# A change to a kernel

A Trainium2 kernel in raw Bass. Each change is traced through the code before it is run; then its result is given, and at the end why.

## The inputs

From the reference program:

~~~python
kernel_name = 'mk_prb_d1_jaxref_r4_553093'
_drawn_inputs = setup_inputs
def setup_inputs(seed: int=0):
    np.random.seed(seed)
    _w = jnp.asarray
    def _L0_attn_setup():
        import jax, jax.numpy as jnp
        import numpy as np
        B, N, D_IN, D_OUT, H = (2, 512, 256, 256, 16)
        HEAD_DIM = D_OUT // H
        key = jax.random.key(seed)
        ks = jax.random.split(key, 8)
        s = 0.02
        return {'x': jax.random.normal(ks[0], (B, N, D_IN), dtype=jnp.float32), 'Wq': jax.random.normal(ks[1], (D_IN, D_OUT), dtype=jnp.float32) * s, 'Wk': jax.random.normal(ks[2], (D_IN, D_OUT), dtype=jnp.float32) * s, 'Wv': jax.random.normal(ks[3], (D_IN, D_OUT), dtype=jnp.float32) * s, 'Wo': jax.random.normal(ks[4], (D_OUT, D_OUT), dtype=jnp.float32) * s, 'bo': jnp.zeros((D_OUT,), dtype=jnp.float32), 'w': jax.random.uniform(ks[5], (H,), dtype=jnp.float32), 'v': jax.random.uniform(ks[6], (H,), dtype=jnp.float32)}
    _L0_attn_in = _L0_attn_setup()
    def _L0_ffn_setup():
        import jax, jax.numpy as jnp
        import numpy as np
        E = 8
        TOPK = 2
        SCALE = 2.0
        key = jax.random.key(seed)
        ks = jax.random.split(key, 12)
        B, S, D, F, R = (2, 128, 256, 1024, 16)
        w = lambda k, shp: jax.random.normal(k, shp, dtype=jnp.float32) * 0.02
        return {'hidden_states': jax.random.normal(ks[0], (B, S, D), dtype=jnp.float32), 'gate_w': w(ks[1], (E, D)), 'w_gate': w(ks[2], (F, D)), 'w_up': w(ks[3], (F, D)), 'w_down': w(ks[4], (D, F)), 'A1': w(ks[5], (E, R, D)), 'B1': w(ks[6], (E, F, R)), 'A3': w(ks[7], (E, R, D)), 'B3': w(ks[8], (E, F, R)), 'A2': w(ks[9], (E, R, F)), 'B2': w(ks[10], (E, D, R))}
    _L0_ffn_in = _L0_ffn_setup()
    _d = {'L0_attn_x': _L0_attn_in['x'], 'L0_attn_Wq': _L0_attn_in['Wq'], 'L0_attn_Wk': _L0_attn_in['Wk'], 'L0_attn_Wv': _L0_attn_in['Wv'], 'L0_attn_Wo': _L0_attn_in['Wo'], 'L0_attn_bo': _L0_attn_in['bo'], 'L0_attn_w': _L0_attn_in['w'], 'L0_attn_v': _L0_attn_in['v'], 'L0_ffn_gate_w': _L0_ffn_in['gate_w'], 'L0_ffn_w_gate': _L0_ffn_in['w_gate'], 'L0_ffn_w_up': _L0_ffn_in['w_up'], 'L0_ffn_w_down': _L0_ffn_in['w_down'], 'L0_ffn_A1': _L0_ffn_in['A1'], 'L0_ffn_B1': _L0_ffn_in['B1'], 'L0_ffn_A3': _L0_ffn_in['A3'], 'L0_ffn_B3': _L0_ffn_in['B3'], 'L0_ffn_A2': _L0_ffn_in['A2'], 'L0_ffn_B2': _L0_ffn_in['B2']}
    _x0 = _d['L0_attn_x']
    _d['L0_attn_x'] = jax.random.normal(jax.random.fold_in(jax.random.key(seed), 1), (4, 2048, 256), dtype=_x0.dtype)
    del _x0
    return _d
def setup_inputs(seed=0):
    import zlib
    import numpy as np
    out = dict(_drawn_inputs(seed))
    spreads = {'L0_attn_bo': (0.0, 2.0)}
    factors = {'L0_attn_Wq': 8.0,
     'L0_attn_Wk': 8.0,
     'L0_attn_Wv': 8.0,
     'L0_attn_Wo': 8.0,
     'L0_attn_w': 8.0,
     'L0_attn_v': 8.0,
     'L0_ffn_gate_w': 8.0,
     'L0_ffn_A1': 8.0,
     'L0_ffn_B1': 8.0,
     'L0_ffn_A3': 8.0,
     'L0_ffn_B3': 8.0,
     'L0_ffn_A2': 8.0,
     'L0_ffn_B2': 8.0}
    for name, (base, spread) in spreads.items():
        noise = np.random.default_rng([zlib.crc32(name.encode()), seed]).standard_normal(out[name].shape)
        drawn = base * np.exp(spread * noise) if base else spread * noise
        out[name] = jnp.asarray(drawn.astype(out[name].dtype))
    for name, factor in factors.items():
        out[name] = (out[name] * factor).astype(out[name].dtype)
    return out
~~~

## The kernel

This version passes the check below. Parts that the changes do not touch are left out, as marked.

~~~python
import concourse.bass as bass
from concourse import mybir
from contextlib import ExitStack
F32 = mybir.dt.float32
BF16 = mybir.dt.bfloat16
F16 = mybir.dt.float16
U32 = mybir.dt.uint32
ALU = mybir.AluOpType
ACT = mybir.ActivationFunctionType
P = 128
B, N, D = 4, 2048, 256
H, HD = 16, 16
F, E, R = 1024, 8, 16
ER = E * R
EPS = 1e-5
LORA_SCALE = 2.0
DT = D // P
FT = F // P
G = 512
GT = G // P
GB = N // G
TT = B * N // P
UW = 2 * ER + E
YW = D + ER
NP = 3
QK_STORES = 2 * DT * NP
def ffn_and_projections(nc, x, wq, wk, wv, bo, x_cols, wg, wu, b1, b3, wda, b2, q_parts, k_parts, y_dram, v_all, ident):
    ctx = ExitStack()
    with ctx:
        def sb(name, shape, dt=F32):
            return ctx.enter_context(nc.sbuf_tensor(name, shape, dt))
        def sem(name):
            return ctx.enter_context(nc.semaphore(name))
# ... lines 34 to 67 left out
        ps = ctx.enter_context(nc.psum_tensor("ps", [P, 8, G], F32))
        weights_in, bo_in, ident_in = sem("weights_in"), sem("bo_in"), sem("ident_in")
        consts = sem("consts")
# ... lines 71 to 89 left out
        scaled = sem("scaled")
# ... lines 91 to 95 left out
        NJ = len(jobs)
# ... lines 97 to 104 left out
        def _(sp):
            def group(g, b, gb):
                sp.wait_ge(xn_done, g + 1)
                sp.dma_start(x_sb[:], x[bass.ds(b, 1), bass.ds(gb * G, G), :].rearrange("a (t p) d -> p (a t) d", p=P)).then_inc(x_in, 16)
            def stores(g, b, gb):
                for m in range(2 * DT):
                    sp.wait_ge(parts_done, g * (2 * DT) + m + 1)
                    dst = (q_parts if m < DT else k_parts)
                    for a in range(NP):
                        hh = H // DT
                        sp.dma_start(dst[(m % DT) * hh:(m % DT + 1) * hh, bass.ds(b, 1), a, :, bass.ds(gb * G, G)].rearrange("h a d t -> h (a d) t"),
                                     parts[:, m, a, :]).then_inc(qk_stored, 16)
                sp.wait_ge(y_done, g + 1)
                sp.dma_start(y_dram[bass.ds(b, 1), bass.ds(gb * G, G), :].rearrange("a (t p) d -> p (a t) d", p=P), y_sb[:]).then_inc(y_stored, 16)
            sp.dma_start(bo_sb[:], bo.rearrange("(a n) -> a n", a=1).to_broadcast([P, D])).then_inc(bo_in, 16)
            with sp.Fori(0, B) as b:
                with sp.Fori(0, GB) as gb:
                    g = b * GB + gb
                    group(g, b, gb)
                    stores(g, b, gb)
            sp.wait_ge(qk_stored, 16 * QK_STORES * B * GB + 16)
            sp.wait_ge(y_stored, 16 * B * GB + 16)
        @block.gpsimd
        def _(pool):
            nc.gpsimd.memset(ident[:], 0.0).then_inc(ident_step, 1)
            pool.wait_ge(ident_step, 1)
            nc.gpsimd.affine_select(out=ident[:], in_=ident[:], compare_op=ALU.not_equal, fill=1.0, base=0,
                                    pattern=[[-1, P]], channel_multiplier=1).then_inc(consts, 1)
            nc.gpsimd.iota(expert_of[:], pattern=[[0, 2], [1, E], [0, R]], base=0, channel_multiplier=0,
                           allow_small_or_imprecise_dtypes=True).then_inc(consts, 1)
            nc.gpsimd.memset(eps_col[:], EPS).then_inc(consts, 1)
            for free, n in ((xn_done, 1), (y_stored, 16), (qk_stored, 16)):
                pool.sem_inc(free, n)
        @block.scalar
        def _(act_e):
            for dst, src in weight_loads:
                act_e.dma_start(dst, src).then_inc(weights_in, 16)
            act_e.wait_ge(consts, 3)
            with act_e.Fori(0, B * GB) as g:
                act_e.wait_ge(stats_done, g + 1)
                nc.scalar.activation(std[:], mean_var[:, :, 1], ACT.Sqrt, bias=eps_col[:]).then_inc(std_done, 1)
                for t in range(DT):
                    act_e.wait_ge(xT_psum, g * DT + t + 1)
                    nc.scalar.activation(xnT[:, t, :], ps[:, t, :], ACT.Copy).then_inc(xT_done, 1)
                for t in range(2):
                    act_e.wait_ge(v_psum, g * 2 + t + 1)
                    nc.scalar.activation(v_all[:, bass.ds(g * GT + 2 * t, 2), :].rearrange("p t d -> p (t d)"), ps[:, t, :], ACT.Copy).then_inc(v_done, 1)
                for t in range(GT):
                    act_e.wait_ge(u_psum, g * GT + t + 1)
                    nc.scalar.activation(u_sb[:, t, :], ps[:, (6 + t) % 8, 0:UW], ACT.Copy).then_inc(u_done, 1)
                act_e.wait_ge(dl_done, g + 1)
                nc.scalar.activation(edl[:], dlogit[:], ACT.Exp).then_inc(edl_done, 1)
                for n in range(4):
                    act_e.wait_ge(loraT_psum, g * 4 + n + 1)
                    nc.scalar.activation(loraT[:, n // 2, n % 2, :], ps[:, 2 + n, :], ACT.Copy).then_inc(loraT_done, 1)
                for n, (f, s) in enumerate(jobs):
                    act_e.wait_ge(h_psum, g * NJ + n + 1)
                    if n >= 3:
                        act_e.wait_ge(act_done, g * NJ + n - 2)
                    nc.scalar.activation(silu[:, n % 3, :], ps[:, 2 * (f % 3), :], ACT.Silu).then_inc(silu_done, 1)
                act_e.wait_ge(zT_psum, g + 1)
                nc.scalar.activation(zT[:], ps[:, 0, :], ACT.Copy).then_inc(zT_done, 1)
        @block.vector
        def _(dve):
            dve.wait_ge(weights_in, 16 * len(weight_loads))
            for n, w in enumerate((b1_sb, b3_sb, b2_sb)):
                nc.vector.tensor_scalar(w[:], w[:], LORA_SCALE, None, ALU.mult).then_inc(scaled, 1)
            dve.wait_ge(bo_in, 16)
            dve.wait_ge(consts, 3)
            with dve.Fori(0, B * GB) as g:
                dve.wait_ge(x_in, g * 16 + 16)
# ... lines 176 to 178 left out
                dve.wait_ge(bn_done, g * GT + GT)
                nc.vector.tensor_tensor(y_sb[:], x_sb[:], bo_sb[:].unsqueeze(1).to_broadcast([P, GT, D]), ALU.add).then_inc(y_begun, 1)
                for t in range(GT):
                    last = nc.vector.bn_aggr(mean_var[:, t, :], bn[:, t, :])
                last.then_inc(stats_done, 1)
                dve.wait_ge(std_done, g + 1)
                nc.vector.reciprocal(rstd[:], std[:]).then_inc(rstd_done, 1)
                dve.wait_ge(rstd_done, g + 1)
                for t in range(GT):
# ... lines 188 to 201 left out
                for t in range(GT):
                    nc.vector.max(top[:, t, :], u_sb[:, t, 2 * ER:UW]).then_inc(top_done, 1)
                dve.wait_ge(top_done, g * GT + GT)
                nc.vector.tensor_tensor(dlogit[:], top[:, :, 1], top[:, :, 0], ALU.subtract).then_inc(dl_done, 1)
# ... lines 206 to 218 left out
                dve.wait_ge(edl_done, g + 1)
                nc.vector.tensor_scalar(den[:], edl[:], 1.0, None, ALU.add).then_inc(den_done, 1)
                dve.wait_ge(den_done, g + 1)
                nc.vector.reciprocal(rw[:, 0, :], den[:]).then_inc(rw0_done, 1)
                dve.wait_ge(rw0_done, g + 1)
                nc.vector.tensor_tensor(rw[:, 1, :], edl[:], rw[:, 0, :], ALU.mult).then_inc(rw_done, 1)
                dve.wait_ge(rw_done, g + 1)
                for n, (f, s) in enumerate(jobs):
                    dve.wait_ge(silu_done, g * NJ + n + 1)
                    nc.vector.tensor_tensor(act[:, s, f, :], ps[:, 2 * (f % 3) + 1, :], silu[:, n % 3, :], ALU.mult).then_inc(act_done, 1)
                for t in range(GT):
                    for s in range(2):
# ... lines 231 to 236 left out
                        nc.vector.scalar_tensor_tensor(out=y_sb[:, t, :], in0=ps[:, 6 + s, 0:D], scalar=rw[:, s, t:t + 1],
                                                       in1=y_sb[:, t, :], op0=ALU.mult, op1=ALU.add).then_inc(y_step, 1)
                        nc.vector.scalar_tensor_tensor(out=(z_b if s else z_a)[:, t, :], in0=expert_of[:, 0:ER], scalar=chosen[:, t, s:s + 1],
                                                       in1=ps[:, 6 + s, D:YW], op0=ALU.is_equal, op1=ALU.mult).then_inc(y_used, 1)
                for t in range(GT):
                    dve.wait_ge(y_used, g * (2 * GT) + 2 * t + 1)
                    nc.vector.tensor_scalar(z_w[:, t, :], z_a[:, t, :], rw[:, 0, t:t + 1], None, ALU.mult).then_inc(zw_done, 1)
                for t in range(GT):
                    dve.wait_ge(y_used, g * (2 * GT) + 2 * t + 2)
# ... lines 246 to 250 left out
                dve.wait_ge(y_step, g * (2 * GT) + 2 * GT)
                nc.vector.tensor_tensor(y_sb[:].rearrange("p t d -> p (t d)"), ps[:, 2:4, :].rearrange("p t d -> p (t d)"), y_sb[:].rearrange("p t d -> p (t d)"), ALU.add).then_inc(y_done, 1)
        @block.tensor
        def _(pe):
            mm = nc.tensor.matmul
            pe.wait_ge(weights_in, 16 * len(weight_loads))
            pe.wait_ge(scaled, 3)
            pe.wait_ge(consts, 3)
            with pe.Fori(0, B * GB) as g:
                pe.wait_ge(xn_done, g + 2)
# ... lines 261 to 328 left out
BATCHES_OF_BODY = 2
QT = N // P
SLOT = 1024
CHUNK = 512
CB = CHUNK // P
QW = 32
ROWS = 8 * HD
MASKED = -1e30
SM_SCALE = 1.0 / HD ** 0.5
OG = G // P
def attention(nc, q_parts, k_parts, w, v, v_all, ident, ctx_all):
    ctx = ExitStack()
    with ctx:
        def sb(name, shape, dt=F32):
            return ctx.enter_context(nc.sbuf_tensor(name, shape, dt))
        def sem(name):
            return ctx.enter_context(nc.semaphore(name))
        dist = sb("dist", [P, N], F16)
        factor = sb("factor", [P, N])
        past = sb("past", [P, P])
        hide = sb("hide", [P, P])
        w_neg, v_bc, ev1 = sb("w_neg", [P, H]), sb("v_bc", [P, H]), sb("ev1", [P, H])
        qx = [sb(f"qx{j}", [P, N], BF16) for j in range(BATCHES_OF_BODY)]
        kx = [sb(f"kx{j}", [P, N], BF16) for j in range(BATCHES_OF_BODY)]
        vx = [sb(f"vx{j}", [P, QT, QW]) for j in range(BATCHES_OF_BODY)]
        none = sb("none", [P, QW], BF16)
        rows = [sb(f"rows{i}", [P, N]) for i in range(4)]
        top = sb("row_max", [P, 8])
        unused = sb("unused", [P, 1])
        probs = [sb(f"probs{i}", [P, CHUNK]) for i in range(4)]
        o_parts = [sb(f"o_parts{i}", [P, G]) for i in range(2)]
        fold = sb("fold", [P, QW])
        inv = sb("inv", [P, 2, OG])
        ps = ctx.enter_context(nc.psum_tensor("ps_attn", [P, 8, G], F32))
        const_step, consts, wv_in, wv_done, ev_done = (sem(n) for n in ("const_step", "a_consts", "wv_in", "wv_done", "ev_done"))
        decay_done, factor_step, factor_done = sem("decay_done"), sem("factor_step"), sem("factor_done")
        qk_in = [sem(f"qk_in{j}") for j in range(BATCHES_OF_BODY)]
        vx_done = sem("vx_done")
        s_psum, scaled = sem("s_psum"), sem("s_scaled")
# ... lines 368 to 372 left out
        tiles = [(j, t) for j in range(BATCHES_OF_BODY) for t in range(QT)]
        slots, chunks = [], []
# ... lines 375 to 378 left out
        NT, NS, NC, NG = len(tiles), len(slots), len(chunks), len(tiles) // OG
        assert NS % 2 == 0 and NC % 4 == 0 and NT % 2 == 0 and NG % 2 == 0
        slots_of = [[c for c, s in enumerate(slots) if s[0] == n] for n in range(NT)]
# ... lines 382 to 388 left out
            parts_of.append(list(range(len(parts), len(parts) + len(ends))))
            parts += [(n, k0, k1) for k0, k1 in zip([0] + ends, ends)]
        NR = len(parts)
        LAG_O, LAG_F = 2, 4
        evac_after = {min(last_chunk[OG * g + OG - 1] + LAG_O, NC - 1): g for g in range(NG)}
        fold_after = {min(last_chunk[OG * g + OG - 1] + LAG_F, NC - 1): g for g in range(NG)}
        LOADS = 5
        BODIES = B // BATCHES_OF_BODY
# ... lines 397 to 400 left out
        def _(sp):
            sp.dma_start(w_neg[:], w.rearrange("(a n) -> a n", a=1).to_broadcast([P, H])).then_inc(wv_in, 16)
            sp.dma_start(v_bc[:], v.rearrange("(a n) -> a n", a=1).to_broadcast([P, H])).then_inc(wv_in, 16)
            with sp.Fori(0, H) as h:
                with sp.Fori(0, BODIES) as bb:
                    for j in range(BATCHES_OF_BODY):
                        b = bb * BATCHES_OF_BODY + j
                        q = q_parts[bass.ds(h, 1), bass.ds(b, 1)].rearrange("h b a d t -> (h b a d) t")
                        k = k_parts[bass.ds(h, 1), bass.ds(b, 1)].rearrange("h b a d t -> (h b a) d t")
                        sp.wait_ge(s_psum, (h * BODIES + bb) * NS + slots_of[(j + 1) * QT - 1][-1] + 1)
                        sp.dma_start(qx[j][0:2 * NP * HD, :], q.unsqueeze(0).to_broadcast([2, NP * HD, N])).then_inc(qk_in[j], 16)
                        sp.dma_start(qx[j][2 * NP * HD:ROWS, :], q[0:2 * HD, :]).then_inc(qk_in[j], 16)
                        for a, (r0, r1) in enumerate(((0, 3), (3, 6), (6, 8))):
                            sp.dma_start(kx[j][r0 * HD:r1 * HD, :], k[a:a + 1].to_broadcast([r1 - r0, HD, N])).then_inc(qk_in[j], 16)
        @block.gpsimd
        def _(pool):
            nc.gpsimd.iota(dist[:], pattern=[[-1, N]], base=N - P, channel_multiplier=1, allow_small_or_imprecise_dtypes=True).then_inc(consts, 1)
            nc.gpsimd.memset(past[:], 1.0).then_inc(const_step, 1)
            nc.gpsimd.memset(hide[:], 0.0).then_inc(const_step, 1)
            nc.gpsimd.memset(fold[:], 0.0).then_inc(const_step, 1)
            nc.gpsimd.memset(none[:], 0.0).then_inc(consts, 1)
            for j in range(BATCHES_OF_BODY):
                nc.gpsimd.memset(vx[j][:], 0.0).then_inc(const_step, 1)
            pool.wait_ge(const_step, 5)
            for j in range(BATCHES_OF_BODY):
                nc.gpsimd.memset(vx[j][:, :, HD:HD + 1], 1.0).then_inc(consts, 1)
            for m, fill in ((past, 0.0), (hide, MASKED)):
                nc.gpsimd.affine_select(out=m[:], in_=m[:], compare_op=ALU.is_ge, fill=fill, base=0,
                                        pattern=[[-1, P]], channel_multiplier=1).then_inc(consts, 1)
            for i in range(CB):
                nc.gpsimd.affine_select(out=fold[:], in_=fold[:], compare_op=ALU.not_equal, fill=1.0, base=-QW * i,
                                        pattern=[[-1, QW]], channel_multiplier=1).then_inc(const_step, 1)
                pool.wait_ge(const_step, 6 + i)
            for free, n in credits:
                pool.sem_inc(free, n)
            pool.wait_ge(consts, 6)
            pool.sem_inc(consts, 1)
            with pool.Fori(0, H) as h:
                with pool.Fori(0, BODIES) as bb:
                    it = h * BODIES + bb
                    for n, (j, t) in enumerate(tiles):
                        if t == 0:
                            pool.wait_ge(pv_done, it * NC + last_chunk[(j + 1) * QT - 1] + 1)
                        pool.wait_ge(row_done, it * NR + parts_of[n][-1] + 1)
                        diag = rows[n % 4][:, t * P:(t + 1) * P]
                        nc.gpsimd.tensor_tensor(diag, diag, hide[:], ALU.add).then_inc(diag_done, 1)
                        if t == 0:
                            nc.gpsimd.tensor_copy(vx[j][:, :, 0:HD], v_all[:, bass.ds((bb * BATCHES_OF_BODY + j) * QT, QT), bass.ds(h * HD, HD)]).then_inc(vx_done, 1)
        @block.scalar
        def _(act_e):
            act_e.wait_ge(wv_in, 32)
            nc.scalar.activation(ev1[:], v_bc[:], ACT.Exp).then_inc(ev_done, 1)
            act_e.wait_ge(wv_done, 3)
            act_e.wait_ge(consts, 7)
            with act_e.Fori(0, H) as h:
                nc.scalar.activation(factor[:], dist[:], ACT.Exp, scale=w_neg[:, bass.ds(h, 1)], bias=v_bc[:, bass.ds(h, 1)]).then_inc(decay_done, 1)
                with act_e.Fori(0, BODIES) as bb:
                    it = h * BODIES + bb
                    for c, (n, kb, m) in enumerate(chunks):
                        act_e.wait_ge(pv_done, it * NC + NC + c - 3)
                        act_e.wait_ge(t_psum, it * NC + NC + c + 1)
                        nc.scalar.activation(probs[c % 4][:, 0:m * P], ps[:, 4 + c % 2, 0:m * P], ACT.Exp, scale=SM_SCALE).then_inc(probs_done, 1)
                        if c in evac_after:
                            g = evac_after[c]
                            act_e.wait_ge(f_psum, it * NG + g + 1)
                            act_e.wait_ge(pv_done, it * NC + NC + last_chunk[OG * g + OG - 1] + 1)
                            nc.scalar.activation(o_parts[g % 2][:], ps[:, 6 + g % 2, :], ACT.Copy).then_inc(o_done, 1)
        @block.vector
        def _(dve):
            dve.wait_ge(wv_in, 32)
            nc.vector.tensor_scalar(w_neg[:], w_neg[:], -1.0, None, ALU.mult).then_inc(wv_done, 1)
            dve.wait_ge(ev_done, 1)
            nc.vector.tensor_scalar(ev1[:], ev1[:], 1.0, None, ALU.add).then_inc(wv_done, 1)
            dve.wait_ge(consts, 7)
            nc.vector.tensor_scalar(dist[:], dist[:], 0.0, None, ALU.max).then_inc(wv_done, 1)
            dve.wait_ge(wv_done, 3)
            with dve.Fori(0, H) as h:
                dve.wait_ge(decay_done, h + 1)
                nc.vector.tensor_scalar(factor[:], factor[:], 1.0, None, ALU.add).then_inc(factor_step, 1)
                dve.wait_ge(factor_step, h * 3 + 1)
                nc.vector.reciprocal(factor[:], factor[:]).then_inc(factor_step, 1)
                dve.wait_ge(factor_step, h * 3 + 2)
                nc.vector.tensor_scalar(factor[:], factor[:], ev1[:, bass.ds(h, 1)], None, ALU.mult).then_inc(factor_step, 1)
                dve.wait_ge(factor_step, h * 3 + 3)
                nc.vector.tensor_tensor(factor[:, N - P:N], factor[:, N - P:N], past[:], ALU.mult).then_inc(factor_done, 1)
                with dve.Fori(0, BODIES) as bb:
                    it = h * BODIES + bb
                    def normalise(g):
                        j, tg = (OG * g) // QT, (OG * g) % QT
                        o = ps[:, 6 + g % 2, 0:OG * QW].rearrange("p (t c) -> p t c", c=QW)
                        dve.wait_ge(f_psum, it * NG + g + 3)
                        nc.vector.reciprocal(inv[:, g % 2, :], o[:, :, HD]).then_inc(inv_done, 1)
                        dve.wait_ge(inv_done, it * NG + g + 1)
                        nc.vector.tensor_tensor(ctx_all[:, bass.ds((bb * BATCHES_OF_BODY + j) * QT + tg, OG), bass.ds(h * HD, HD)], o[:, :, 0:HD],
                                                inv[:, g % 2, :].unsqueeze(2).to_broadcast([P, OG, HD]), ALU.mult).then_inc(normed, 1)
                    norm_at = {}
                    for c, g in fold_after.items():
                        norm_at.setdefault(min(chunks[min(c + 1, NC - 1)][0] + 2, NT), []).append(g)
                    def scale(c):
                        n, k0, kn = slots[c]
                        col = N - P - tiles[n][1] * P + k0
                        so_far = top[:, (c - 1) % 8:(c - 1) % 8 + 1] if k0 else 0.0
                        nc.vector.tensor_tensor_reduce(out=rows[n % 4][:, k0:k0 + kn], in0=ps[:, 2 * (c % 2):2 * (c % 2) + 2, :].rearrange("p a b -> p (a b)")[:, 0:kn],
                                                       in1=factor[:, col:col + kn], scale=1.0, scalar=so_far,
                                                       op0=ALU.mult, op1=ALU.max, accum_out=top[:, c % 8:c % 8 + 1]).then_inc(scaled, 1)
                    def less_max(r):
                        n, k0, k1 = parts[r]
                        c = slots_of[n][-1]
                        nc.vector.tensor_scalar(rows[n % 4][:, k0:k1], rows[n % 4][:, k0:k1], 0.0, top[:, c % 8:c % 8 + 1], ALU.max, ALU.subtract).then_inc(row_done, 1)
                    for n in range(NT):
                        for g in norm_at.get(n, []):
                            normalise(g)
                        c = slots_of[n][0]
                        dve.wait_ge(s_psum, it * NS + NS + c + 1)
                        dve.wait_ge(t_psum, it * NC + (NC + last_chunk[n - 4] if n >= 4 else last_chunk[n + NT - 4]) + 1)
                        if n == 0:
                            dve.wait_ge(factor_done, h + 1)
                            nc.vector.memset(unused[:], 0.0)
                        else:
                            dve.wait_ge(scaled, it * NS + c + 2)
                            for r in parts_of[n - 1][:1 if len(slots_of[n]) == 2 else 2]:
                                less_max(r)
                        scale(c)
                        if len(slots_of[n]) == 2:
                            dve.wait_ge(s_psum, it * NS + NS + c + 2)
                            dve.wait_ge(scaled, it * NS + c + 3)
                            less_max(parts_of[n - 1][1])
                            scale(c + 1)
                    dve.wait_ge(scaled, it * NS + NS + 2)
                    less_max(parts_of[NT - 1][0])
                    for g in norm_at.get(NT, []):
                        normalise(g)
        @block.tensor
        def _(pe):
            mm = nc.tensor.matmul
            pe.wait_ge(consts, 7)
            with pe.Fori(0, H * BODIES) as it:
                def scores(c):
                    n, k0, kn = slots[c]
                    j, t = tiles[n]
                    if t == 0:
                        pe.wait_ge(qk_in[j], it * (16 * LOADS) + 16 * LOADS)
                    pe.wait_ge(scaled, it * NS + c + 1)
                    for i, k in enumerate(range(0, kn, G)):
                        wd = min(G, kn - k)
                        last = mm(ps[:, 2 * (c % 2) + i, 0:wd], qx[j][:, t * P:(t + 1) * P], kx[j][:, k0 + k:k0 + k + wd], start=True, stop=True)
                    last.then_inc(s_psum, 1)
                def transposed(c):
                    n, kb, m = chunks[c]
                    pe.wait_ge(row_done, it * NR + next(r for r in parts_of[n] if parts[r][2] > kb * P) + 1)
                    if c == last_chunk[n]:
                        pe.wait_ge(diag_done, it * NT + n + 1)
                    pe.wait_ge(probs_done, it * NC + c + 1)
                    for i in range(m):
                        last = nc.tensor.transpose(ps[:, 4 + c % 2, i * P:(i + 1) * P], rows[n % 4][:, (kb + i) * P:(kb + i + 1) * P], ident[:])
                    last.then_inc(t_psum, 1)
                def output(c):
                    n, kb, m = chunks[c]
                    j, t = tiles[n]
                    g = n // OG
                    if kb == 0 and t == 0:
                        pe.wait_ge(vx_done, it * BATCHES_OF_BODY + j + 1)
                    if kb == 0 and n % OG == 0:
                        pe.wait_ge(normed, it * NG + g + 1)
                    pe.wait_ge(probs_done, it * NC + c + 3)
                    cols = slice((n % OG) * P, (n % OG + 1) * P)
                    for i in range(CB):
                        o = ps[i * QW:(i + 1) * QW, 6 + g % 2, cols]
                        if i < m:
                            last = mm(o, vx[j][:, kb + i, :], probs[c % 4][:, i * P:(i + 1) * P], start=(kb == 0), stop=(kb + i + CB > t))
                        elif kb == 0:
                            last = mm(o, none[:], kx[j][:, 0:P], start=True, stop=True)
                    last.then_inc(pv_done, 1)
                def folded(g):
                    pe.wait_ge(o_done, it * NG + g + 1)
                    for i in range(OG):
                        last = mm(ps[:, 6 + g % 2, i * QW:(i + 1) * QW], o_parts[g % 2][:, i * P:(i + 1) * P], fold[:], start=True, stop=True)
                    last.then_inc(f_psum, 1)
                for c in slots_of[0] + slots_of[1]:
                    scores(c)
                for n in range(NT):
                    ahead = list(slots_of[n + 2]) if n + 2 < NT else []
                    for c in chunks_of[n]:
                        transposed(c)
                        if ahead:
                            scores(ahead.pop(0))
                        if c:
                            output(c - 1)
                            if c - 1 in fold_after:
                                folded(fold_after[c - 1])
                    for c in ahead:
                        scores(c)
                output(NC - 1)
                folded(fold_after[NC - 1])
def output_projection(nc, wo, y_dram, ctx_all, ident, out):
    ctx = ExitStack()
    with ctx:
        def sb(name, shape, dt=F32):
            return ctx.enter_context(nc.sbuf_tensor(name, shape, dt))
        def sem(name):
            return ctx.enter_context(nc.semaphore(name))
# ... lines 602 to 604 left out
        ps = ctx.enter_context(nc.psum_tensor("ps_out", [P, 8, G], F32))
# ... lines 606 to 609 left out
        NGR = B * GB
# ... lines 611 to 613 left out
        @block.sync
        def _(sp):
            sp.dma_start(wo_sb[:], wo.rearrange("(t p) c -> p t c", p=P)).then_inc(wo_in, 16)
            for g in range(2):
                sp.dma_start(y[g][:], y_rows[g]).then_inc(y_in[g], 16)
            for g in range(NGR):
                sp.wait_ge(summed, g + 1)
                sp.dma_start(out_rows[g], y[g % 2][:]).then_inc(stored[g % 2], 16)
                if g + 2 < NGR:
                    sp.wait_ge(stored[g % 2], 16 * (g // 2 + 1))
                    sp.dma_start(y[g % 2][:], y_rows[g + 2]).then_inc(y_in[g % 2], 16)
            for i in range(2):
                sp.wait_ge(stored[i], 16 * (NGR // 2))
        @block.scalar
        def _(act_e):
            for g in range(NGR):
                if g >= 2:
                    act_e.wait_ge(a_psum, g - 1)
                for t in range(DT):
                    act_e.wait_ge(cT_psum, g * DT + t + 1)
                    nc.scalar.activation(ctxT[g % 2][:, t, :], ps[:, 2 * (g % 2) + t, :], ACT.Copy).then_inc(cT_done, 1)
        @block.vector
        def _(dve):
            for g in range(NGR):
                dve.wait_ge(y_in[g % 2], 16 * (g // 2 + 1))
                dve.wait_ge(a_psum, g + 1)
                y2 = y[g % 2][:].rearrange("p t d -> p (t d)")
                nc.vector.tensor_tensor(y2, ps[:, 4 + 2 * (g % 2):6 + 2 * (g % 2), :].rearrange("p t d -> p (t d)"), y2, ALU.add).then_inc(summed, 1)
        @block.tensor
        def _(pe):
            pe.wait_ge(wo_in, 16)
            def transposes(g):
                if g >= 2:
                    pe.wait_ge(cT_done, (g - 1) * DT)
                for t in range(DT):
                    for i in range(GT):
                        last = nc.tensor.transpose(ps[:, 2 * (g % 2) + t, i * P:(i + 1) * P], ctx_all[:, g * GT + i, t * P:(t + 1) * P], ident[:])
                    last.then_inc(cT_psum, 1)
            transposes(0)
            for g in range(NGR):
                if g + 1 < NGR:
                    transposes(g + 1)
                pe.wait_ge(cT_done, (g + 1) * DT)
                if g >= 2:
                    pe.wait_ge(summed, g - 1)
                for i in range(GT):
                    for t in range(DT):
                        last = nc.tensor.matmul(ps[:, 4 + 2 * (g % 2) + i // 2, (i % 2) * D:(i % 2 + 1) * D], ctxT[g % 2][:, t, i * P:(i + 1) * P], wo_sb[:, t, :],
                                                start=(t == 0), stop=(t == DT - 1))
                last.then_inc(a_psum, 1)
def program(nc, x, wq, wk, wv, wo, bo, w, v, x_cols, wg, wu, b1, b3, wda, b2, out):
    ctx = ExitStack()
    with ctx:
        q_parts = nc.dram_tensor("q_parts", [H, B, NP, HD, N], BF16, kind="Internal").ap()
        k_parts = nc.dram_tensor("k_parts", [H, B, NP, HD, N], BF16, kind="Internal").ap()
        y_dram = nc.dram_tensor("y_dram", [B, N, D], F32, kind="Internal").ap()
        v_all = ctx.enter_context(nc.sbuf_tensor("v_all", [P, TT, D], F32))
        ident = ctx.enter_context(nc.sbuf_tensor("ident", [P, P], F32))
        ffn_and_projections(nc, x, wq, wk, wv, bo, x_cols, wg, wu, b1, b3, wda, b2, q_parts, k_parts, y_dram, v_all, ident)
        ctx_all = ctx.enter_context(nc.sbuf_tensor("ctx_all", [P, TT, D], F32))
        attention(nc, q_parts, k_parts, w, v, v_all, ident, ctx_all)
        output_projection(nc, wo, y_dram, ctx_all, ident, out)
def kernel(**inputs):
    import numpy as np
    import concourse.bacc as bacc
    from concourse.bass_utils import run_bass_kernel_spmd
    a = {n.replace("L0_", ""): np.asarray(t) for n, t in inputs.items()}
    flat = lambda t: t.transpose(2, 0, 1).reshape(t.shape[2], -1)
    er = lambda t: t.transpose(0, 2, 1).reshape(ER, -1)
    arrays = {
        "x": a["attn_x"], "wq": a["attn_Wq"], "wk": a["attn_Wk"], "wv": a["attn_Wv"], "wo": a["attn_Wo"], "bo": a["attn_bo"],
        "w": a["attn_w"], "v": a["attn_v"],
        "x_cols": np.concatenate([flat(a["ffn_A1"]), flat(a["ffn_A3"]), a["ffn_gate_w"].T], axis=1),
        "wg": a["ffn_w_gate"].T, "wu": a["ffn_w_up"].T, "b1": er(a["ffn_B1"]), "b3": er(a["ffn_B3"]),
        "wda": np.concatenate([a["ffn_w_down"].T, flat(a["ffn_A2"])], axis=1), "b2": er(a["ffn_B2"]),
    }
    arrays = {n: np.ascontiguousarray(t) for n, t in arrays.items()}
    nc = bacc.Bacc("TRN2", target_bir_lowering=False, num_devices=1)
    args = {n: nc.dram_tensor(n, t.shape, F32, kind="ExternalInput").ap() for n, t in arrays.items()}
    out = nc.dram_tensor("out", [B, N, D], F32, kind="ExternalOutput").ap()
    program(nc, out=out, **args)
    return run_bass_kernel_spmd(nc, [arrays], core_ids=[0]).results[0]["out"]
~~~

## The check

Each version is built for the chip and then run in the instruction-level simulator with its race detector on. The run must end, and the outputs must be finite and agree with the reference within bounds. A version can fail by a data race, a semaphore race, a deadlock, NaN or inf, wrong values, a read of memory that it has not written, or a refusal by the build. The simulator fills memory that was never written with NaN and refuses most reads of bytes that still belong to an earlier tile.

## Change 1, to the kernel above

~~~diff
--- before.py
+++ after.py
@@ -335,24 +335,28 @@
 ROWS = 8 * HD
 MASKED = -1e30
 SM_SCALE = 1.0 / HD ** 0.5
+TABLE = P - 1 + N
 OG = G // P
-def attention(nc, q_parts, k_parts, w, v, v_all, ident, ctx_all):
+def attention(nc, q_parts, k_parts, table, w, v, v_all, ident, ctx_all):
     ctx = ExitStack()
     with ctx:
         def sb(name, shape, dt=F32):
             return ctx.enter_context(nc.sbuf_tensor(name, shape, dt))
         def sem(name):
             return ctx.enter_context(nc.semaphore(name))
-        dist = sb("dist", [P, N], F16)
+        DC = N // P
+        zero = sb("zero", [P, P])
         factor = sb("factor", [P, N])
-        past = sb("past", [P, P])
+        factor_next = sb("factor_next", [P, N])
         hide = sb("hide", [P, P])
         w_neg, v_bc, ev1 = sb("w_neg", [P, H]), sb("v_bc", [P, H]), sb("ev1", [P, H])
         qx = [sb(f"qx{j}", [P, N], BF16) for j in range(BATCHES_OF_BODY)]
         kx = [sb(f"kx{j}", [P, N], BF16) for j in range(BATCHES_OF_BODY)]
         vx = [sb(f"vx{j}", [P, QT, QW]) for j in range(BATCHES_OF_BODY)]
         none = sb("none", [P, QW], BF16)
-        rows = [sb(f"rows{i}", [P, N]) for i in range(4)]
+        rows = [sb(f"rows{i}", [P, N - (3 - i) * P]) for i in range(4)]
+        factors = rows[0][:, 0:H * DC].rearrange("p (h c) -> p h c", h=H)
+        dist = rows[1][:, 0:DC]
         top = sb("row_max", [P, 8])
         unused = sb("unused", [P, 1])
         probs = [sb(f"probs{i}", [P, CHUNK]) for i in range(4)]
@@ -361,7 +365,8 @@
         inv = sb("inv", [P, 2, OG])
         ps = ctx.enter_context(nc.psum_tensor("ps_attn", [P, 8, G], F32))
         const_step, consts, wv_in, wv_done, ev_done = (sem(n) for n in ("const_step", "a_consts", "wv_in", "wv_done", "ev_done"))
-        decay_done, factor_step, factor_done = sem("decay_done"), sem("factor_step"), sem("factor_done")
+        decay_done, factor_step, table_stored = sem("decay_done"), sem("factor_step"), sem("table_stored")
+        factor_in, factor_taken, spare_stored = sem("factor_in"), sem("factor_taken"), sem("spare_stored")
         qk_in = [sem(f"qk_in{j}") for j in range(BATCHES_OF_BODY)]
         vx_done = sem("vx_done")
         s_psum, scaled = sem("s_psum"), sem("s_scaled")
@@ -389,7 +394,9 @@
             parts_of.append(list(range(len(parts), len(parts) + len(ends))))
             parts += [(n, k0, k1) for k0, k1 in zip([0] + ends, ends)]
         NR = len(parts)
-        LAG_O, LAG_F = 2, 4
+        LAG_O, LAG_F = 3, 4
+        LAG_P = 2
+        LEAD = 3
         evac_after = {min(last_chunk[OG * g + OG - 1] + LAG_O, NC - 1): g for g in range(NG)}
         fold_after = {min(last_chunk[OG * g + OG - 1] + LAG_F, NC - 1): g for g in range(NG)}
         LOADS = 5
@@ -401,21 +408,41 @@
         def _(sp):
             sp.dma_start(w_neg[:], w.rearrange("(a n) -> a n", a=1).to_broadcast([P, H])).then_inc(wv_in, 16)
             sp.dma_start(v_bc[:], v.rearrange("(a n) -> a n", a=1).to_broadcast([P, H])).then_inc(wv_in, 16)
+            for m in (q_parts, k_parts):
+                sp.dma_start(m[H, 0:BATCHES_OF_BODY], m[0, 0:BATCHES_OF_BODY]).then_inc(spare_stored, 16)
+            sp.wait_ge(factor_step, 3)
+            for dst, src in [(table[0:H, P - 1:TABLE], factors), (table[H:H + 1, P - 1:TABLE], factors[:, 0:1, :])]:
+                sp.dma_start(dst.rearrange("h (p c) -> p h c", p=P), src).then_inc(table_stored, 16)
+            sp.dma_start(table[:, 0:P - 1], zero[0:H + 1, 0:P - 1]).then_inc(table_stored, 16)
+            def load_factor(h):
+                sp.dma_start(factor_next[:], bass.AP(tensor=table.tensor, offset=h * TABLE, ap=[[1, P], [1, N]])).then_inc(factor_in, 16)
+            def load_qk(pair, j):
+                q = q_pairs[bass.ds(pair, 1)].rearrange("n r t -> (n r) t")
+                k = k_pairs[bass.ds(pair, 1)].rearrange("n (a d) t -> (n a) d t", d=HD)
+                sp.dma_start(qx[j][0:2 * NP * HD, :], q.unsqueeze(0).to_broadcast([2, NP * HD, N])).then_inc(qk_in[j], 16)
+                sp.dma_start(qx[j][2 * NP * HD:ROWS, :], q[0:2 * HD, :]).then_inc(qk_in[j], 16)
+                for a, (r0, r1) in enumerate(((0, 3), (3, 6), (6, 8))):
+                    sp.dma_start(kx[j][r0 * HD:r1 * HD, :], k[a:a + 1].to_broadcast([r1 - r0, HD, N])).then_inc(qk_in[j], 16)
+            q_pairs, k_pairs = (m.rearrange("h b a d t -> (h b) (a d) t") for m in (q_parts, k_parts))
+            for j in range(BATCHES_OF_BODY):
+                load_qk(j, j)
+            sp.wait_ge(table_stored, 48)
+            load_factor(0)
+            sp.wait_ge(spare_stored, 32)
             with sp.Fori(0, H) as h:
+                sp.wait_ge(factor_taken, h + 1)
+                load_factor(h + 1)
                 with sp.Fori(0, BODIES) as bb:
                     for j in range(BATCHES_OF_BODY):
-                        b = bb * BATCHES_OF_BODY + j
-                        q = q_parts[bass.ds(h, 1), bass.ds(b, 1)].rearrange("h b a d t -> (h b a d) t")
-                        k = k_parts[bass.ds(h, 1), bass.ds(b, 1)].rearrange("h b a d t -> (h b a) d t")
-                        sp.wait_ge(s_psum, (h * BODIES + bb) * NS + slots_of[(j + 1) * QT - 1][-1] + 1)
-                        sp.dma_start(qx[j][0:2 * NP * HD, :], q.unsqueeze(0).to_broadcast([2, NP * HD, N])).then_inc(qk_in[j], 16)
-                        sp.dma_start(qx[j][2 * NP * HD:ROWS, :], q[0:2 * HD, :]).then_inc(qk_in[j], 16)
-                        for a, (r0, r1) in enumerate(((0, 3), (3, 6), (6, 8))):
-                            sp.dma_start(kx[j][r0 * HD:r1 * HD, :], k[a:a + 1].to_broadcast([r1 - r0, HD, N])).then_inc(qk_in[j], 16)
+                        sp.wait_ge(s_psum, (h * BODIES + bb) * NS + NS + slots_of[(j + 1) * QT - 1][-1] + 1)
+                        load_qk(h * B + bb * BATCHES_OF_BODY + BATCHES_OF_BODY + j, j)
+            for j in range(BATCHES_OF_BODY):
+                sp.wait_ge(qk_in[j], 16 * LOADS * (H * BODIES + 1))
+            sp.wait_ge(factor_in, 16 * (H + 1))
         @block.gpsimd
         def _(pool):
-            nc.gpsimd.iota(dist[:], pattern=[[-1, N]], base=N - P, channel_multiplier=1, allow_small_or_imprecise_dtypes=True).then_inc(consts, 1)
-            nc.gpsimd.memset(past[:], 1.0).then_inc(const_step, 1)
+            nc.gpsimd.iota(dist, pattern=[[1, DC]], base=0, channel_multiplier=DC, allow_small_or_imprecise_dtypes=True).then_inc(consts, 1)
+            nc.gpsimd.memset(zero[:], 0.0).then_inc(const_step, 1)
             nc.gpsimd.memset(hide[:], 0.0).then_inc(const_step, 1)
             nc.gpsimd.memset(fold[:], 0.0).then_inc(const_step, 1)
             nc.gpsimd.memset(none[:], 0.0).then_inc(consts, 1)
@@ -424,16 +451,15 @@
             pool.wait_ge(const_step, 5)
             for j in range(BATCHES_OF_BODY):
                 nc.gpsimd.memset(vx[j][:, :, HD:HD + 1], 1.0).then_inc(consts, 1)
-            for m, fill in ((past, 0.0), (hide, MASKED)):
-                nc.gpsimd.affine_select(out=m[:], in_=m[:], compare_op=ALU.is_ge, fill=fill, base=0,
-                                        pattern=[[-1, P]], channel_multiplier=1).then_inc(consts, 1)
+            nc.gpsimd.affine_select(out=hide[:], in_=hide[:], compare_op=ALU.is_ge, fill=MASKED, base=0,
+                                    pattern=[[-1, P]], channel_multiplier=1).then_inc(consts, 1)
             for i in range(CB):
                 nc.gpsimd.affine_select(out=fold[:], in_=fold[:], compare_op=ALU.not_equal, fill=1.0, base=-QW * i,
                                         pattern=[[-1, QW]], channel_multiplier=1).then_inc(const_step, 1)
                 pool.wait_ge(const_step, 6 + i)
             for free, n in credits:
                 pool.sem_inc(free, n)
-            pool.wait_ge(consts, 6)
+            pool.wait_ge(consts, 5)
             pool.sem_inc(consts, 1)
             with pool.Fori(0, H) as h:
                 with pool.Fori(0, BODIES) as bb:
@@ -450,10 +476,11 @@
         def _(act_e):
             act_e.wait_ge(wv_in, 32)
             nc.scalar.activation(ev1[:], v_bc[:], ACT.Exp).then_inc(ev_done, 1)
-            act_e.wait_ge(wv_done, 3)
-            act_e.wait_ge(consts, 7)
+            act_e.wait_ge(wv_done, 2)
+            act_e.wait_ge(consts, 6)
+            for h in range(H):
+                nc.scalar.activation(factors[:, h, :], dist, ACT.Exp, scale=w_neg[:, h:h + 1], bias=v_bc[:, h:h + 1]).then_inc(decay_done, 1)
             with act_e.Fori(0, H) as h:
-                nc.scalar.activation(factor[:], dist[:], ACT.Exp, scale=w_neg[:, bass.ds(h, 1)], bias=v_bc[:, bass.ds(h, 1)]).then_inc(decay_done, 1)
                 with act_e.Fori(0, BODIES) as bb:
                     it = h * BODIES + bb
                     for c, (n, kb, m) in enumerate(chunks):
@@ -471,18 +498,17 @@
             nc.vector.tensor_scalar(w_neg[:], w_neg[:], -1.0, None, ALU.mult).then_inc(wv_done, 1)
             dve.wait_ge(ev_done, 1)
             nc.vector.tensor_scalar(ev1[:], ev1[:], 1.0, None, ALU.add).then_inc(wv_done, 1)
-            dve.wait_ge(consts, 7)
-            nc.vector.tensor_scalar(dist[:], dist[:], 0.0, None, ALU.max).then_inc(wv_done, 1)
-            dve.wait_ge(wv_done, 3)
+            dve.wait_ge(consts, 6)
+            dve.wait_ge(wv_done, 2)
+            dve.wait_ge(decay_done, H)
+            nc.vector.tensor_scalar(factors, factors, 1.0, None, ALU.add).then_inc(factor_step, 1)
+            dve.wait_ge(factor_step, 1)
+            nc.vector.reciprocal(factors, factors).then_inc(factor_step, 1)
+            dve.wait_ge(factor_step, 2)
+            nc.vector.tensor_tensor(factors, factors, ev1[:].unsqueeze(2).to_broadcast([P, H, DC]), ALU.mult).then_inc(factor_step, 1)
             with dve.Fori(0, H) as h:
-                dve.wait_ge(decay_done, h + 1)
-                nc.vector.tensor_scalar(factor[:], factor[:], 1.0, None, ALU.add).then_inc(factor_step, 1)
-                dve.wait_ge(factor_step, h * 3 + 1)
-                nc.vector.reciprocal(factor[:], factor[:]).then_inc(factor_step, 1)
-                dve.wait_ge(factor_step, h * 3 + 2)
-                nc.vector.tensor_scalar(factor[:], factor[:], ev1[:, bass.ds(h, 1)], None, ALU.mult).then_inc(factor_step, 1)
-                dve.wait_ge(factor_step, h * 3 + 3)
-                nc.vector.tensor_tensor(factor[:, N - P:N], factor[:, N - P:N], past[:], ALU.mult).then_inc(factor_done, 1)
+                dve.wait_ge(factor_in, h * 16 + 16)
+                nc.vector.tensor_copy(factor[:], factor_next[:]).then_inc(factor_taken, 1)
                 with dve.Fori(0, BODIES) as bb:
                     it = h * BODIES + bb
                     def normalise(g):
@@ -495,13 +521,14 @@
                                                 inv[:, g % 2, :].unsqueeze(2).to_broadcast([P, OG, HD]), ALU.mult).then_inc(normed, 1)
                     norm_at = {}
                     for c, g in fold_after.items():
-                        norm_at.setdefault(min(chunks[min(c + 1, NC - 1)][0] + 2, NT), []).append(g)
+                        norm_at.setdefault(min(chunks[min(c + LAG_P, NC - 1)][0] + LEAD, NT), []).append(g)
                     def scale(c):
                         n, k0, kn = slots[c]
-                        col = N - P - tiles[n][1] * P + k0
+                        at_k0 = tiles[n][1] * P + P - 1 - k0
+                        row = factor[:, at_k0::-1] if at_k0 == kn - 1 else factor[:, at_k0:at_k0 - kn:-1]
                         so_far = top[:, (c - 1) % 8:(c - 1) % 8 + 1] if k0 else 0.0
                         nc.vector.tensor_tensor_reduce(out=rows[n % 4][:, k0:k0 + kn], in0=ps[:, 2 * (c % 2):2 * (c % 2) + 2, :].rearrange("p a b -> p (a b)")[:, 0:kn],
-                                                       in1=factor[:, col:col + kn], scale=1.0, scalar=so_far,
+                                                       in1=row, scale=1.0, scalar=so_far,
                                                        op0=ALU.mult, op1=ALU.max, accum_out=top[:, c % 8:c % 8 + 1]).then_inc(scaled, 1)
                     def less_max(r):
                         n, k0, k1 = parts[r]
@@ -514,7 +541,7 @@
                         dve.wait_ge(s_psum, it * NS + NS + c + 1)
                         dve.wait_ge(t_psum, it * NC + (NC + last_chunk[n - 4] if n >= 4 else last_chunk[n + NT - 4]) + 1)
                         if n == 0:
-                            dve.wait_ge(factor_done, h + 1)
+                            dve.wait_ge(factor_taken, h + 1)
                             nc.vector.memset(unused[:], 0.0)
                         else:
                             dve.wait_ge(scaled, it * NS + c + 2)
@@ -533,18 +560,20 @@
         @block.tensor
         def _(pe):
             mm = nc.tensor.matmul
-            pe.wait_ge(consts, 7)
+            pe.wait_ge(consts, 6)
+            def scores(it, c):
+                n, k0, kn = slots[c]
+                j, t = tiles[n]
+                if t == 0:
+                    pe.wait_ge(qk_in[j], it * (16 * LOADS) + 16 * LOADS)
+                pe.wait_ge(scaled, it * NS + c + 1)
+                for i, k in enumerate(range(0, kn, G)):
+                    wd = min(G, kn - k)
+                    last = mm(ps[:, 2 * (c % 2) + i, 0:wd], qx[j][:, t * P:(t + 1) * P], kx[j][:, k0 + k:k0 + k + wd], start=True, stop=True)
+                last.then_inc(s_psum, 1)
+            for c in range(2):
+                scores(0, c)
             with pe.Fori(0, H * BODIES) as it:
-                def scores(c):
-                    n, k0, kn = slots[c]
-                    j, t = tiles[n]
-                    if t == 0:
-                        pe.wait_ge(qk_in[j], it * (16 * LOADS) + 16 * LOADS)
-                    pe.wait_ge(scaled, it * NS + c + 1)
-                    for i, k in enumerate(range(0, kn, G)):
-                        wd = min(G, kn - k)
-                        last = mm(ps[:, 2 * (c % 2) + i, 0:wd], qx[j][:, t * P:(t + 1) * P], kx[j][:, k0 + k:k0 + k + wd], start=True, stop=True)
-                    last.then_inc(s_psum, 1)
                 def transposed(c):
                     n, kb, m = chunks[c]
                     pe.wait_ge(row_done, it * NR + next(r for r in parts_of[n] if parts[r][2] > kb * P) + 1)
@@ -576,21 +605,23 @@
                     for i in range(OG):
                         last = mm(ps[:, 6 + g % 2, i * QW:(i + 1) * QW], o_parts[g % 2][:, i * P:(i + 1) * P], fold[:], start=True, stop=True)
                     last.then_inc(f_psum, 1)
-                for c in slots_of[0] + slots_of[1]:
-                    scores(c)
+                for n in range(2, LEAD):
+                    for c in slots_of[n]:
+                        scores(it, c)
                 for n in range(NT):
-                    ahead = list(slots_of[n + 2]) if n + 2 < NT else []
+                    ahead = [(it, c) for c in slots_of[n + LEAD]] if n + LEAD < NT else [(it + 1, c) for c in slots_of[n + LEAD - NT] if c < 2]
                     for c in chunks_of[n]:
                         transposed(c)
                         if ahead:
-                            scores(ahead.pop(0))
-                        if c:
-                            output(c - 1)
-                            if c - 1 in fold_after:
-                                folded(fold_after[c - 1])
-                    for c in ahead:
-                        scores(c)
-                output(NC - 1)
+                            scores(*ahead.pop(0))
+                        if c >= LAG_P:
+                            output(c - LAG_P)
+                            if c - LAG_P in fold_after:
+                                folded(fold_after[c - LAG_P])
+                    for job in ahead:
+                        scores(*job)
+                for c in range(NC - LAG_P, NC):
+                    output(c)
                 folded(fold_after[NC - 1])
 def output_projection(nc, wo, y_dram, ctx_all, ident, out):
     ctx = ExitStack()
@@ -664,14 +695,15 @@
 def program(nc, x, wq, wk, wv, wo, bo, w, v, x_cols, wg, wu, b1, b3, wda, b2, out):
     ctx = ExitStack()
     with ctx:
-        q_parts = nc.dram_tensor("q_parts", [H, B, NP, HD, N], BF16, kind="Internal").ap()
-        k_parts = nc.dram_tensor("k_parts", [H, B, NP, HD, N], BF16, kind="Internal").ap()
+        q_parts = nc.dram_tensor("q_parts", [H + 1, B, NP, HD, N], BF16, kind="Internal").ap()
+        k_parts = nc.dram_tensor("k_parts", [H + 1, B, NP, HD, N], BF16, kind="Internal").ap()
+        table = nc.dram_tensor("table", [H + 1, TABLE], F32, kind="Internal").ap()
         y_dram = nc.dram_tensor("y_dram", [B, N, D], F32, kind="Internal").ap()
         v_all = ctx.enter_context(nc.sbuf_tensor("v_all", [P, TT, D], F32))
         ident = ctx.enter_context(nc.sbuf_tensor("ident", [P, P], F32))
         ffn_and_projections(nc, x, wq, wk, wv, bo, x_cols, wg, wu, b1, b3, wda, b2, q_parts, k_parts, y_dram, v_all, ident)
         ctx_all = ctx.enter_context(nc.sbuf_tensor("ctx_all", [P, TT, D], F32))
-        attention(nc, q_parts, k_parts, w, v, v_all, ident, ctx_all)
+        attention(nc, q_parts, k_parts, table, w, v, v_all, ident, ctx_all)
         output_projection(nc, wo, y_dram, ctx_all, ident, out)
 def kernel(**inputs):
     import numpy as np
~~~

### Trace

1. The diff, in order.
   - `table` is a new DRAM parameter. `dist` and `past` go; `zero` and `factor_next` come. `rows[i]` shrinks to `N - (3 - i) * P` columns. `factors` and `dist` become views of `rows[0]` and `rows[1]`.
   - New semaphores: `table_stored`, `factor_in`, `factor_taken`, `spare_stored`. `factor_done` goes. `LAG_O` becomes 3; `LAG_P = 2` and `LEAD = 3` are new.
   - SP: copies a spare head, stores the table, loads factors per head, and loads q/k one body ahead.
   - Pool: iota on 16 columns, one select fewer, `consts` target 6.
   - ACT: 16 small Exps up front.
   - DVE: factor arithmetic once, then a copy per head; reversed `factor` slices; later `norm_at`.
   - PE: `scores(it, c)` runs three tiles ahead and into the next body; `output` lags by 2.
   - `program`: DRAM heads go to `H + 1`; `table` is `[17, 2175]`.

2. Space. Per partition in bytes: `v_all`, `ctx_all` and `ident` 131584; `factor` and `factor_next` 16384; `zero` and `hide` 1024; the three `[P, H]` 192; qx and kx 16384; vx 4096; none 64; rows 6656+7168+7680+8192 = 29696; top and unused 36; probs 8192; o_parts 4096; fold 128; inv 32. The total is 211908. The Trainium skill's SBUF page gives about 208 KiB usable, 212992. Padding `unused` costs a few dozen bytes more. About 1 KiB remains, so it fits, tightly. Growth over the passing version is 8192 + 512 − 4096 − 512 − 3072 = 1024.

3. Shrunken rows. Tile n uses `rows[n % 4]`, and `QT` = 16 keeps n % 4 equal to t % 4. The largest t in each class is 12, 13, 14, 15, needing 13, 14, 15, 16 blocks: 1664, 1792, 1920, 2048 columns. These are exactly the new widths. `factors` takes 256 columns of `rows[0]`, `dist` 16 of `rows[1]`.

4. Do the views outlive their rows? `scale(0)` overwrites `rows[0]` while the table DMAs read `factors`. DVE first passes `factor_in >= 16`; `load_factor(0)` is issued after `sp.wait_ge(table_stored, 48)`, which is three DMAs of 16. `dist` is last read by the Exps, and DVE passed `decay_done >= H`. Both are ordered.

5. Constants. `consts` gets iota, `none`, two vx ones and hide: 5, then the `sem_inc` makes 6. `const_step` gets zero, hide, fold and two vx: 5, matching the wait; fold then waits 6+i. `wv_done` gets 2. `zero` reaches SP through consts 6, DVE, `factor_step` 3.

6. Table values. `dist` = 16p + c, and `"h (p c) -> p h c"` puts it at column 127 + 16p + c, so `table[h, 127 + d]` holds f(d). Columns 0 to 126 are zeroed on all 17 rows, and row 16 is filled from head 0. `load_factor` gives `factor[p, j] = table[p + j]`; the last index is 127 + 2047 = 2174 = TABLE − 1. For key k in tile t, d = 128t + p − k needs j = 128t + 127 − k, which is `at_k0` descending. t=0: at_k0 127, kn 128, `127::-1`. t=8 first slot: 1151 down past 127; second slot k0=1024, kn=128: 127, `::-1`. t=15 second slot: at_k0 1023, kn 1024. Negative d reads zero, the role `past` had. A step of −1 is a named VectorE step in the skill's perf-mode text.

7. Factor double buffer. Could the copy overwrite `factor` under an earlier scale? The previous body's end has `dve.wait_ge(scaled, it * NS + NS + 2)`, all scales done with credit 2. Could the next load overwrite `factor_next` early? `load_factor(h + 1)` waits `factor_taken >= h + 1`. Scales wait `factor_taken` at n == 0. The last load is row 16, which exists; the final wait is 16*17, equal to 17 loads.

8. q/k loads. Bodies run 0 to 31; the preload takes pairs 0 and 1, body `it` loads pair 2·it+2+j, at most 65. Pairs 64 and 65 are `[H, 0:2]`, copied under `spare_stored` 32 before the loop. `s_psum` has credit NS (DVE waits `it*NS + NS + c + 1`), so the new wait means this body's last tile of j is finished, and no unread q/k is overwritten. The dummy matmul also reads `kx[j]`, but only for t ≤ 2, long before tile 15's scores. `qk_in` ends at 80*33, as waited.

9. Scores ahead. Before the loop slots 0 and 1 are issued; in the body slot 2; then n+3. At n=29 comes next body's slot 0, at n=30 slot 1, at n=31 slot 2 is filtered by `c < 2`. Each slot is issued once. `scaled` wait `(it+1)*NS + 1` means slot NS−2 is drained, and NS is even so banks 0/1 match. Does PE at n=29 hang on it? Slot NS−2 belongs to tile 31, whose scores went out at n=28; DVE needs only `t_psum` of tile 27 and tile 30's scale. It proceeds. The last body computes two unused slots from pair 64, written data.

10. Output lag. ACT's exp c needs output c−4; PE at chunk c has issued c−2 only after transposing c, and transpose c needs exp c−2. No cycle. Evacuation at last+3 needs output(last), issued at chunk last+2, before transpose last+3. Fold is at index last+4, issued at chunk last+6.

11. Normalise placement. Chunks per half body: 40, with last chunks 3, 11, 23, 39. g=0: fold at chunk 9, tile 6, normalise at n=9; group 2's first output is chunk 12, issued at 14 in tile 8, and it waits for DVE to reach 9, which needs scores 8 issued at n=5. g=3: fold at chunk 45, tile 20, normalise at 23; group 5's output 44 is issued at chunk 46 in tile 21, after tile 24's first slot, which needs only tile 22 scaled. DVE gets to 23 with scores 22 from n=19. g=5: n=28, before output 64 at chunk 66. g=6 and 7 come at NT, after `less_max`; nothing in PE's remaining body needs them except through `folded`, which needs ACT alone. No deadlock.

12. Tail: `output(NC−2)`, `output(NC−1)`, then fold 7. Fold 6 is at index 67 of 80, so none is skipped. Output order is unchanged, so `start` flags keep their sequence in banks 6 and 7. Lines 382-388 and the credit list are left out; their values were inferred from the waits.

13. Weighing. Every suspicion closed. The riskiest access is `factors` inside `rows[0]`, closed by `sp.wait_ge(table_stored, 48)` before `load_factor(0)`, with `dve.wait_ge(factor_in, h * 16 + 16)`. What remains open is the builder's acceptance of the reversed slice and register offset, and the narrow space margin. A pass is the forecast.

Verdict before the run: it passes the check (chance of passing: 85 in 100).

### Result

The version passed the check.

## Why change 1 passed

A near version deadlocked:

~~~text
DeadlockException: Deadlock detected!
simulate(): machine quiescent with 7 timeline(s) still parked — deadlock:
  The program has branches, so an instruction said to be still to come may never run.
  Core 0: PE is stuck at I-3735 (Matmult, kernel.py:572): s_scaled (Sem166) is 1538 and must be >= 1539. Everything found on this core that adds to it has run; DVE I-4379 (ISA, kernel.py:530) is the last in program order.
[cut]
~~~

From that version to this one:

~~~diff
--- before.py
+++ after.py
@@ -572,7 +572,6 @@
                     last = mm(ps[:, 2 * (c % 2) + i, 0:wd], qx[j][:, t * P:(t + 1) * P], kx[j][:, k0 + k:k0 + k + wd], start=True, stop=True)
                 last.then_inc(s_psum, 1)
-            for n in range(LEAD):
-                for c in slots_of[n]:
-                    scores(0, c)
+            for c in range(2):
+                scores(0, c)
             with pe.Fori(0, H * BODIES) as it:
                 def transposed(c):
@@ -607,9 +606,12 @@
                         last = mm(ps[:, 6 + g % 2, i * QW:(i + 1) * QW], o_parts[g % 2][:, i * P:(i + 1) * P], fold[:], start=True, stop=True)
                     last.then_inc(f_psum, 1)
+                for n in range(2, LEAD):
+                    for c in slots_of[n]:
+                        scores(it, c)
                 for n in range(NT):
-                    ahead = [(it, c) for c in slots_of[n + LEAD]] if n + LEAD < NT else [(it + 1, c) for c in slots_of[n + LEAD - NT]]
+                    ahead = [(it, c) for c in slots_of[n + LEAD]] if n + LEAD < NT else [(it + 1, c) for c in slots_of[n + LEAD - NT] if c < 2]
                     for c in chunks_of[n]:
                         transposed(c)
-                        if ahead and n < NT - 1:
+                        if ahead:
                             scores(*ahead.pop(0))
                         if c >= LAG_P:
@@ -617,12 +619,9 @@
                             if c - LAG_P in fold_after:
                                 folded(fold_after[c - LAG_P])
-                    if n < NT - 1:
-                        for job in ahead:
-                            scores(*job)
+                    for job in ahead:
+                        scores(*job)
                 for c in range(NC - LAG_P, NC):
                     output(c)
                 folded(fold_after[NC - 1])
-                for job in ahead:
-                    scores(*job)
 def output_projection(nc, wo, y_dram, ctx_all, ident, out):
     ctx = ExitStack()
~~~

The riskiest place is the last trip of PE's loop, where `scores` is issued for a body that DVE never runs. The code's rule is `pe.wait_ge(scaled, it * NS + c + 1)`. Here `NS` is 48, `H * BODIES` is 32, and DVE's end-of-body wait `it * NS + NS + 2` implies a credit of 2. All scales together with that credit give 32*48 + 2 = 1538.

With `it + 1` = 32, slot 0 needs 1537 and slot 1 needs 1538, and both are met. Slot 2 would need 1539: the first scale of a 33rd body. The filter `if c < 2` stops that request, and `for n in range(2, LEAD)` issues slot 2 at the start of its own body, where DVE will scale slot 0.

The near version had no filter and ran the leftover `ahead` after the last `folded`. Its message reports exactly this: `s_scaled (Sem166) is 1538 and must be >= 1539`, with everything that adds to it already run. On earlier trips the same request could be met, because the next body's DVE follows; only the last one could not. In the kernel before the change, every `scores` call belonged to the current body.

On a chip. No chip run of this version is shown, and a pass in the simulator leaves that open.

The trace in hindsight. The forecast was right. Step 9 decided it: it saw slot 2 "filtered by `c < 2`" and showed that the wait `(it+1)*NS + 1` can be met. It did not work out slot 1's 1538 or say that slot 2 would need 1539 on the last trip.

One wording is false. Step 6 says "1151 down past 127"; `factor[:, 1151:127:-1]` stops at 128, which gives its 1024 columns.

Steps 7 to 12 took credits from waits, since the `credits` list is not printed, and step 2 guessed the padding. The pass settles step 13's open doubts for build and simulator: the reversed slice, the register offset and the space were accepted.

To carry over. When a loop issues work for its next trip, put the last trip's numbers into every wait of that work and compare them with the most the other engines will ever add, starting credits included.
